# A change to a kernel

A Trainium2 kernel in raw Bass. Each change is traced through the code before it is run; then its result is given, and at the end why.

## The inputs

From the reference program:

~~~python
kernel_name = 'mk_seq_postln_d1_jaxref_r4_b9ac87'
~~~

The reference program's inputs, by name, type and shape:

~~~text
L0_attn_x: float32 [4, 1024, 256]
L0_attn_Wq: float32 [256, 256]
L0_attn_Wk: float32 [256, 256]
L0_attn_Wv: float32 [256, 512]
L0_attn_Wg: float32 [256, 512]
L0_attn_gk_w1: float32 [256, 16]
L0_attn_gk_w2: float32 [16, 256]
L0_attn_gk_b: float32 [256]
L0_attn_Wo: float32 [512, 256]
L0_attn_rms_w: float32 [128]
L0_ffn_w1_w: float32 [1024, 256]
L0_ffn_w1_s: float32 [1024]
L0_ffn_w2_w: float32 [1024, 256]
L0_ffn_w2_s: float32 [1024]
L0_ffn_h1_w: float32 [1024, 1024]
L0_ffn_h1_s: float32 [1024]
L0_ffn_h2_w: float32 [1024, 1024]
L0_ffn_h2_s: float32 [1024]
L0_ffn_w3_w: float32 [256, 1024]
L0_ffn_w3_s: float32 [256]
~~~

## The kernel

This version passes the check below. Parts that the changes do not touch are left out, as marked.

~~~python
import numpy as np
import concourse.bass as bass
from concourse import mybir
from contextlib import ExitStack
F32 = mybir.dt.float32
F32R = mybir.dt.float32r
I32 = mybir.dt.int32
ALU = mybir.AluOpType
ACT = mybir.ActivationFunctionType
AX = mybir.AxisListType.X
P = 128
B, T, D = 4, 1024, 256
H, HK, HV = 4, 64, 128
LR = 16
DV = H * HV
C = 128
NT = T // C
TOK = B * C
KC = D // P
HP = H // 2
G = HP * B
LEVELS = 7
HID = 1024
MC = HID // P
EPS = 1e-5
GATE_NORM = 16.0
NQ = HP * 8
NL = HP * 7
NG = 15
N123 = 2 * KC * HID + MC * D
NH = MC * HID
LOOKS = 4
NCHECK = NT * LOOKS
CW = (N123 + 2 * NH) // NCHECK
def level_masks():
    m = np.zeros((P, LEVELS, 64), np.float32)
    for l in range(LEVELS):
        s = 1 << l
        for col in range(64):
            block = col // s
            m[2 * s * block:2 * s * block + s, l, col] = 1.0
    return m
def build(nc, x, xT, w_attn, w_o, gk1, gk2, gk_b, rms_w, w123, wh1, wh2, s_in, w3_s, consts, level_mask, out):
    ctx = ExitStack()
    with ctx:
        def sem(name):
            return ctx.enter_context(nc.semaphore(name))
        def sb_in(scope):
            return lambda name, shape, dt=F32: scope.enter_context(nc.sbuf_tensor(name, shape, dt))
        sb = sb_in(ctx)
        ps = ctx.enter_context(nc.psum_tensor("ps", [P, 8, 512], F32))
        bank_g = [0, 1, 2]
        bank_x = 3
        bank_o = [4, 5]
# ... lines 55 to 57 left out
        def x1_tile(t):
            return x1[:, bass.ds(t * (B * D), B * D)]
        def x1_row(t, b):
            return x1[:, bass.ds(t * (B * D) + b * D, D)]
# ... lines 62 to 66 left out
        flag_i = sb("flag_i", [P, 1], I32)
# ... lines 68 to 77 left out
        rrms = small[:, 96:112]
        flag_p = small[:, 112:113]
        flag_f = small[:, 113:114]
        unequal = small[:, 120:120 + NCHECK]
# ... lines 82 to 111 left out
        rounded = a_("rounded", [P, CW], F32R)
        stage = a_("stage", [P, 2, CW])
        wo_hi = a_("wo_hi", [P, H, D], F32R)
        wo_lo = a_("wo_lo", [P, H, D], F32R)
        og = a_("og", [P, B, DV])
# ... lines 117 to 124 left out
        def total(l):
            n = C >> l
            if l == 0:
                return decay[:, :, :]
            flat = tot[:, :, :].rearrange("p g c -> p (g c)")
            return flat[:, tot_at[l]:tot_at[l] + G * n].rearrange("p (g n) -> p g n", g=G)
# ... lines 131 to 147 left out
        dw = nc.dram_tensor("dw", [P, N123 + 2 * NH], F32, kind="Internal").ap()
        consts_in = sem("consts_in")
        gates_in = sem("gates_in")
        wqk_in = sem("wqk_in")
        wrest_in = sem("wrest_in")
        copied = sem("copied")
        w123_in = sem("w123_in")
        wh1_in = sem("wh1_in")
        wh2_in = sem("wh2_in")
        stage_in = [sem("stage_in0"), sem("stage_in1")]
        rounded_done = sem("rounded_done")
        checked = sem("checked")
        flag_done = sem("flag_done")
# ... lines 161 to 191 left out
        og_ready = sem("og_ready")
# ... lines 193 to 201 left out
        rrms_done = sem("rrms_done")
# ... lines 203 to 205 left out
        flag_local = sem("flag_local")
        flag_all = sem("flag_all")
# ... lines 208 to 228 left out
        def wait_alone(eng, semaphore, value):
            eng.wait_ge(semaphore, value)
            eng.sem_inc(passed[eng.engine], 1)
        def g_vg(t, j):
            return t * NG + (7 + j)
        def g_next(t, j):
            return t * NG + (15 + j)
        @block.sync
        def _(sp):
# ... lines 238 to 246 left out
            sp.dma_start(rms[:], rms_w.partition_broadcast(P)).then_inc(consts_in, 16)
            sp.dma_start(w3s[:], w3_s.partition_broadcast(P)).then_inc(consts_in, 16)
            sp.dma_start(scales[:], s_in).then_inc(consts_in, 16)
            sp.dma_start(dw[:, 0:N123], w123).then_inc(copied, 16)
            sp.dma_start(dw[:, N123:N123 + NH], wh1).then_inc(copied, 16)
            sp.dma_start(dw[:, N123 + NH:], wh2).then_inc(copied, 16)
            sp.wait_ge(copied, 48)
            sp.dma_start(w123r[:].bitcast(F32), dw[:, 0:N123]).then_inc(w123_in, 16)
            def stage_piece(t, i, free=True):
                if free:
                    sp.wait_ge(checked, t * LOOKS + i - 1)
                sp.dma_start(stage[:, i % 2, :], dw[:, bass.ds(t * LOOKS * CW + i * CW, CW)]).then_inc(stage_in[i % 2], 16)
            def tile_loads(t, more_x=True, first=False):
                stage_piece(t, 0, free=not first)
                stage_piece(t, 1, free=not first)
                if more_x:
                    sp.wait_ge(x_split, t + 1)
                    sp.dma_start(xs[:], xT[bass.ds(t + 1, 1)].rearrange("o p c n -> (o p) c n")).then_inc(x_in, 16)
                if not first:
                    sp.wait_ge(y_out, t * B)
                sp.dma_start(xtok[:], x[:, bass.ds(t * C, C), :].rearrange("b p d -> p b d")).then_inc(xtok_in, 16)
                stage_piece(t, 2)
                stage_piece(t, 3)
            tile_loads(0, first=True)
            with sp.Fori(1, NT - 1) as t:
                tile_loads(t)
            tile_loads(NT - 1, more_x=False)
            sp.wait_ge(g_done, g_vg(NT - 1, 8))
            sp.wait_ge(lev_out, NT * NL)
            sp.dma_start(wh1r[:].bitcast(F32), dw[:, N123:N123 + NH].rearrange("p (c n) -> p c n", c=MC)).then_inc(wh1_in, 16)
            sp.wait_ge(o_done, NT * B)
            sp.dma_start(wh2r[:].bitcast(F32), dw[:, N123 + NH:].rearrange("p (c n) -> p c n", c=MC)).then_inc(wh2_in, 16)
            with sp.Fori(0, NT) as t:
                sp.wait_ge(y2_ready, t + 1)
# ... lines 281 to 284 left out
        def _(pe):
            def split_product(dst, pairs):
                n = 3 * len(pairs)
                i = 0
                for w_hi, w_lo, x_h, x_l in pairs:
                    for a, b in ((w_hi, x_h), (w_hi, x_l), (w_lo, x_h)):
                        last = nc.tensor.matmul(dst, a, b, start=i == 0, stop=i == n - 1)
                        i += 1
                return last
            def feature_group(n, j, t_is_first=False):
                if not (t_is_first and j < 3):
                    pe.wait_ge(g_out, n - 2)
# ... lines 297 to 310 left out
                last.then_inc(g_done, 1)
            def token_group(t, j):
                pe.wait_ge(g_out, g_vg(t, j) - 2)
                b = j % B
                off = 2 * D if j < B else 4 * D
                last = split_product(ps[:, bank_g[(7 + j) % 3], :], [
                    (x_hi[:, c, b * C:(b + 1) * C], x_lo[:, c, b * C:(b + 1) * C],
                     wa_hi[:, c, off:off + DV], wa_lo[:, c, off:off + DV]) for c in range(KC)])
                last.then_inc(g_done, 1)
            def level(t, l, first=False):
                s = 1 << l
                for hp in range(HP):
                    pe.wait_ge(q_ready, t * NQ + HP * l + hp + 1)
                    if l == 0:
                        pe.wait_ge(g_out, t * NG + 7)
                        if not first:
                            pe.wait_ge(st_out, t * B - 1 + hp)
                    else:
                        pe.wait_ge(k_ready, t * NL + HP * (l - 1) + hp + 1)
                        pe.wait_ge(lev_out, t * NL + HP * (l - 1) + hp + 1)
                    for b in range(B):
                        g = hp * B + b
                        right = q2[:, g, :, :].rearrange("p h (n s) -> p h n s", s=2 * s)[:, :, :, s:2 * s]
                        last = nc.tensor.matmul(ps[:, bank_s[hp], b * C:(b + 1) * C], k[:, g, :], right,
                                                start=True, stop=True)
                    last.then_inc(lev_done, 1)
            def diag(t):
                pe.wait_ge(qk_ready, t + 1)
                for g in range(G):
                    last = nc.tensor.matmul(ps[:, bank_x, 2 * g:2 * g + 2], qk[:, g, :], select,
                                            start=True, stop=True)
                last.then_inc(diag_done, 1)
            def transpose_o(t, b):
                if b == 0:
                    pe.wait_ge(diag_out, t + 2)
                else:
                    pe.wait_ge(ogt_lo_out, t * B + b)
                pe.wait_ge(og_ready, t * B + b + 1)
                for h in range(H):
                    last = nc.tensor.transpose(ps[:, bank_x, h * P:(h + 1) * P],
                                               og[:, b, h * P:(h + 1) * P], ident)
                last.then_inc(ogt_done, 1)
            def project_o(t, b):
                pe.wait_ge(ogt_lo_out, t * B + b + 1)
                if b >= 2:
                    pe.wait_ge(y_out, t * B + b - 1)
                split_product(ps[:, bank_o[b % 2], 0:D], [
                    (ogt_hi[:, h, :], ogt_lo[:, h, :], wo_hi[:, h, :], wo_lo[:, h, :])
                    for h in range(H)]).then_inc(wo_done, 1)
# ... lines 360 to 397 left out
            def transpose_x1(src):
                for c in range(KC):
                    for b in range(B):
                        last = nc.tensor.transpose(ps[:, 6 + c, b * C:(b + 1) * C], src(b, c), ident)
                    last.then_inc(tp_done, 1)
            def tile(t, first=False, last=False):
                if first:
                    pe.wait_ge(w_split, 2)
                    pe.wait_ge(consts_in, 5 * 16)
                token_group(t, 0)
                level(t, 0, first)
                diag(t)
                level(t, 1)
                if not first:
                    transpose_o(t - 1, 0)
                token_group(t, 1)
                for b in range(3):
                    level(t, 2 + b)
                    if not first:
                        project_o(t - 1, b)
                        transpose_o(t - 1, b + 1)
                    token_group(t, 2 + b)
                level(t, 5)
                if not first:
                    project_o(t - 1, 3)
                token_group(t, 5)
                level(t, 6)
                token_group(t, 6)
                token_group(t, 7)
                if last:
                    pe.wait_ge(lev_out, NT * NL)
                    transpose_x1(lambda b, c: x1[:, b * D + c * P:b * D + (c + 1) * P])
                    for b in range(B):
                        attend(t, b, first)
                    return
                transpose_k(t)
                nxt = lambda j: feature_group(g_next(t, j), j)
                attend(t, 0, first)
                pe.wait_ge(x_split, t + 2)
                nxt(0)
                new_state(t, 0)
                attend(t, 1, first)
                nxt(1)
                nxt(2)
                new_state(t, 1)
                attend(t, 2, first)
                nxt(3)
                new_state(t, 2)
                attend(t, 3, first)
                nxt(4)
                new_state(t, 3)
                nxt(5)
                nxt(6)
# ... lines 451 to 463 left out
            def ffn(exact):
# ... lines 465 to 474 left out
                def last_heads(b):
                    pe.wait_ge(og_ready, (NT - 1) * B + b + 1)
                    if b == 0:
                        pe.wait_ge(o_out, NT * B)
# ... lines 479 to 484 left out
                def last_project(b):
                    pe.wait_ge(ogt_lo_out, (NT - 1) * B + b + 1)
                    if b:
                        pe.wait_ge(y_out, (NT - 1) * B + b)
                    split_product(ps[:, bank_o[1], 0:D], [
                        (ogt_hi[:, h, :], ogt_lo[:, h, :], wo_hi[:, h, :], wo_lo[:, h, :])
                        for h in range(H)]).then_inc(wo_done, 1)
                def ffn_tile(t, first=False, last=False):
                    for m in range(MC):
                        if m >= 3:
                            pe.wait_ge(ha_ready, t * MC + m - 2)
                        elif first and m == 0:
                            pe.wait_ge(g_out, NT * NG)
                            pe.wait_ge(diag_out, NT)
                            pe.wait_ge(ogt_lo_out, (NT - 1) * B)
                        elif m < 2 and not first:
                            pe.wait_ge(gelu_done, t * 2 * MC - 2 + 2 * m)
                        def ready(c):
                            if m == 0:
                                pe.wait_ge(tp_lo, t * KC + c + 1)
                        bank = pair_1[m % 3]
                        product(ps[:, bank, :], w1r, x1t_hi, x1t_lo, m, ready)
                        product(ps[:, bank + 1, :], w2r, x1t_hi, x1t_lo, m,
                                lambda c: None).then_inc(f1_done, 1)
                        if first and 2 <= m < 6:
                            last_project(m - 2)
                        if first and 1 <= m < 5:
                            last_heads(m - 1)
                    if first:
                        pe.wait_ge(wh1_in, 16)
                    for m in range(MC):
                        if m < 4:
                            pe.wait_ge(ha_ready, t * MC + MC - 1 + m // 2)
                        else:
                            pe.wait_ge(gelu_done, t * 2 * MC + m - 3)
                        def ready(c):
                            if m == 0:
                                pe.wait_ge(lo_ready, t * 3 * MC + c + 1)
                        product(ps[:, m % 4, :], wh1r, ha_hi, ha_lo, m, ready).then_inc(f23_done, 1)
                    if first:
                        pe.wait_ge(wh2_in, 16)
                    for m in range(MC):
                        pe.wait_ge(gelu_done, t * 2 * MC + MC + m - 3)
                        def ready(c):
                            if m == 0:
                                pe.wait_ge(lo_ready, t * 3 * MC + MC + c + 1)
                        product(ps[:, m % 4, :], wh2r, hb_hi, hb_lo, m, ready).then_inc(f23_done, 1)
                    if not last:
                        pe.wait_ge(xcur_ready, t + 1)
                        transpose_x1(lambda b, c: xcur[:, b, c * P:(c + 1) * P])
                    if first:
                        pe.wait_ge(y_out, NT * B)
                    for b in range(B):
                        if not (first and b < 2):
                            pe.wait_ge(f4_out, t * B + b - 1)
                        i = 0
                        for c in range(MC):
                            if b == 0:
                                pe.wait_ge(lo_ready, t * 3 * MC + 2 * MC + c + 1)
                            for half in (ha_hi, ha_lo):
                                mm = nc.tensor.matmul(
                                    ps[:, 4 + b % 2, 0:D], as_is(half[:, c, b * C:(b + 1) * C]),
                                    as_is(w3r[:, c, :]), start=i == 0, stop=i == 2 * MC - 1)
                                i += 1
                        mm.then_inc(f4_done, 1)
# ... lines 550 to 553 left out
            pe.wait_ge(w123_in, 16)
            pe.wait_ge(flag_done, 1)
            odd_weights = pe.value_load(flag_i[0:1, 0:1], min_val=0, max_val=1)
            with pe.If(odd_weights == 0):
# ... lines 558 to 561 left out
        def _(act):
            chain = [0]
            def evacuate(n, j, dst, func, **kw):
                act.wait_ge(g_done, n + 1)
                nc.scalar.activation(dst, ps[0:dst.shape[0], bank_g[j % 3], :], func, **kw).then_inc(g_out, 1)
            def half(hp):
                return slice(hp * B, (hp + 1) * B)
            def feature_out(n, j, t=None):
                if j == 0:
                    if t is not None:
                        act.wait_ge(x1_done, t)
                    evacuate(n, j, r_sb, ACT.Copy)
                elif j < 3:
                    evacuate(n, j, gl[:, half(j - 1), :].rearrange("p b c -> p (b c)"), ACT.Identity,
                             bias=gkb_sb[:, j - 1:j])
                elif j < 5:
                    evacuate(n, j, q[:, half(j - 3), :].rearrange("p b c -> p (b c)"), ACT.Copy,
                             scale=HK ** -0.5)
                else:
                    evacuate(n, j, k[:, half(j - 5), :].rearrange("p b c -> p (b c)"), ACT.Copy)
            def softplus(t, n, first=False):
                act.preload_act_table_set("natural_log_exp_and_others")
                act.wait_ge(g_out, n)
                if not first:
                    act.wait_ge(diag_done, t)
                nc.scalar.activation(ex[:], gl[:], ACT.Abs).then_inc(act_chain, 1)
                act.wait_ge(act_chain, t * 2 + 1)
                nc.scalar.activation(ex[:], ex[:], ACT.Exp, scale=-1.0).then_inc(act_chain, 1)
                act.wait_ge(act_chain, t * 2 + 2)
                nc.scalar.activation(ex[:], ex[:], ACT.Ln, bias=1.0).then_inc(ln_g, 1)
            def decays(t):
                act.wait_ge(neg_g, t + 1)
                nc.scalar.activation(decay[:], ex[:], ACT.Exp, scale=1.0 / GATE_NORM).then_inc(decay_ready, 1)
            def hi_o(t, b):
                act.wait_ge(ogt_done, t * B + b + 1)
                nc.scalar.activation(ogt_hi[:].rearrange("p h c -> p (h c)"), ps[:, bank_x, :],
                                     ACT.Copy).then_inc(ogt_hi_out, 1)
            def v_out(t, b):
                evacuate(g_vg(t, b), 7 + b, v[:, b, :], ACT.Copy)
            def gate_out(t, b):
                evacuate(g_vg(t, 4 + b), 11 + b, gate[:, b, :], ACT.Silu)
            def square(t, b):
                act.wait_ge(o_done, t * B + b + 1)
                if b:
                    act.wait_ge(o_out, t * B + b)
                nc.scalar.activation(sq[:], ps[:, bank_o[b % 2], :], ACT.Square).then_inc(sq_done, 1)
            def x1_hi(t):
                for c in range(KC):
                    act.wait_ge(tp_done, t * KC + c + 1)
                    nc.scalar.activation(x1t_hi[:, c, :], ps[:, 6 + c, :], ACT.Copy).then_inc(tp_hi, 1)
            def root_heads(t):
                act.wait_ge(rms_in, t + 1)
                nc.scalar.activation(sroot, smean, ACT.Sqrt).then_inc(rms_root, 1)
            def tile(t, first=False, last=False):
                v_out(t, 0)
                if not first:
                    root_heads(t - 1)
                    hi_o(t - 1, 0)
                for b in range(1, 4):
                    v_out(t, b)
                    if not first:
                        hi_o(t - 1, b)
                for b in range(4):
                    gate_out(t, b)
                if not first:
                    act.wait_ge(ln_in, t)
                    nc.scalar.activation(sdev, vare, ACT.Sqrt).then_inc(ln_root, 1)
                if last:
                    x1_hi(0)
                    for b in range(B):
                        square(t, b)
                    return
                for hp in range(HP):
                    act.wait_ge(kt_done, t * HP + hp + 1)
                    nc.scalar.activation(kt[:, half(hp), :].rearrange("p b c -> p (b c)"),
                                         ps[:, bank_s[hp], :], ACT.Copy).then_inc(kt_out, 1)
                nxt = lambda j: feature_out(g_next(t, j), j, None if first else t)
                square(t, 0)
                nxt(0)
                square(t, 1)
                nxt(1)
                nxt(2)
                softplus(t + 1, g_next(t, 3))
                square(t, 2)
                nxt(3)
                decays(t + 1)
                square(t, 3)
                nxt(4)
                nxt(5)
                nxt(6)
            act.wait_ge(gates_in, 3 * 16)
            for j in range(3):
                feature_out(j, j)
            softplus(0, 3, first=True)
            for j in range(3, 7):
                feature_out(j, j)
# ... lines 658 to 662 left out
            def hi_part(t, m):
                act.wait_ge(ha_ready, t * MC + m + 1)
                nc.scalar.activation(ha_hi[:, m, :], hf[:, m % 2, :], ACT.Copy).then_inc(hi1_ready, 1)
            def gelu(t, layer, m):
                j = layer * MC + m
                act.wait_ge(f23_done, t * 2 * MC + (j - MC) + 1)
                act.wait_ge(lo_ready, t * 3 * MC + j - 1)
                nc.scalar.activation(hf[:, m % 2, :], ps[:, m % 4, :], ACT.Gelu,
                                     scale=scales[:, layer + 1, m:m + 1]).then_inc(gelu_done, 1)
            def last_heads_hi(b):
                act.wait_ge(ogt_done, (NT - 1) * B + b + 1)
                nc.scalar.activation(ogt_hi[:].rearrange("p h c -> p (h c)"), ps[:, bank_o[0], :],
                                     ACT.Copy).then_inc(ogt_hi_out, 1)
            def root_y2(n):
                act.wait_ge(ln2_in, n)
                nc.scalar.activation(sdev, vare, ACT.Sqrt).then_inc(ln2_root, 1)
            def ffn_tile(t, first=False, last=False):
                for m in range(MC):
                    act.wait_ge(f1_done, t * MC + m + 1)
                    if not (first and m < 2):
                        act.wait_ge(ha_ready, t * MC + m - 1)
                    nc.scalar.activation(sil[:, m % 2, :], ps[:, pair_1[m % 3], :], ACT.Silu,
                                         scale=scales[:, 0, m:m + 1]).then_inc(sil_done, 1)
                    if m:
                        hi_part(t, m - 1)
                    if first and 2 <= m < 6:
                        last_heads_hi(m - 2)
                hi_part(t, MC - 1)
                if first:
                    act.wait_ge(ln_in, NT)
                    nc.scalar.activation(sdev, vare, ACT.Sqrt).then_inc(ln_root, 1)
                else:
                    root_y2(t)
                for m in range(MC):
                    gelu(t, 1, m)
                for m in range(MC):
                    gelu(t, 2, m)
                if not last:
                    x1_hi(t + 1)
# ... lines 702 to 708 left out
        def _(dve):
            def split_x(t):
                dve.wait_ge(x_in, t * 16 + 16)
                nc.vector.tensor_copy(x_hi[:], xs[:]).then_inc(xh_done, 1)
                dve.wait_ge(xh_done, t + 1)
                nc.vector.tensor_tensor(x_lo[:], xs[:], x_hi[:].bitcast(F32), ALU.subtract).then_inc(x_split, 1)
            def start_q(t, hp, n_q):
# ... lines 716 to 721 left out
                op.then_inc(q_ready, 1)
            def level(t, l, first=False):
                s = 1 << l
                n = C // (2 * s)
                for hp in range(HP):
                    gs = slice(hp * B, (hp + 1) * B)
                    dve.wait_ge(lev_done, t * NL + HP * l + hp + 1)
                    dve.wait_ge(q_ready, t * NQ + HP * l + hp + 1)
                    if l or hp or not first:
                        dve.wait_ge(lev_out, t * NL + HP * l + hp)
                    if l == 1:
                        dve.wait_ge(diag_out, t + 1)
                    if l:
                        dve.wait_ge(tot_ready, t * LEVELS + l)
                    for par in range(2):
                        rows = slice(par * HK, (par + 1) * HK)
                        left = total(l)[rows, gs].rearrange("p g (n two) -> p g n two", two=2)[:, :, :, 0:1]
                        right = q2[rows, gs, par, :].rearrange("p g (n s) -> p g n s", s=2 * s)[:, :, :, s:2 * s]
                        op = nc.vector.tensor_tensor(right, right, left.to_broadcast([HK, B, n, s]), ALU.mult)
                    op.then_inc(q_ready, 1)
                    dst = att[:, gs, :, :].rearrange("p g h (n s) -> p (g h) n s", s=2 * s)[:, :, :, s:2 * s]
                    src = ps[:, bank_s[hp], :].rearrange("p (g n s) -> p g n s", n=n, s=s)
                    msk = masks[:, l, :].bitcast(I32).rearrange("p (o n s) -> p o n s", o=1, s=s)
                    nc.vector.copy_predicated(dst, msk.to_broadcast([P, 2 * B, n, s]), src).then_inc(lev_out, 1)
            def diagonal(t):
                dve.wait_ge(lev_out, t * NL + HP)
                wait_alone(dve, diag_done, t + 1)
                src = ps[:, bank_x, 0:2 * G].rearrange("p (g o) -> p g o", o=1)
                msk = ident.bitcast(I32).rearrange("p (o c) -> p o c", o=1)
                nc.vector.copy_predicated(att[:].rearrange("p g h c -> p (g h) c"),
                                          msk.to_broadcast([P, 2 * G, C]),
                                          src.to_broadcast([P, 2 * G, C])).then_inc(diag_out, 1)
            def normed_heads(t):
                dve.wait_ge(rms_root, t + 1)
                nc.vector.reciprocal(rrms, sroot).then_inc(rrms_done, 1)
                dve.wait_ge(rrms_done, t + 1)
                for b in range(B):
                    o_h = og[:, b, :].rearrange("p (h n) -> p h n", h=H)
                    sc = rrms[:, b * H:(b + 1) * H].rearrange("p (h o) -> p h o", o=1)
                    nc.vector.tensor_tensor(o_h, o_h, sc.to_broadcast([P, H, HV]), ALU.mult).then_inc(og_ready, 1)
            def lo_o(t, b):
                dve.wait_ge(ogt_hi_out, t * B + b + 1)
                nc.vector.tensor_tensor(ogt_lo[:].rearrange("p h c -> p (h c)"), ps[:, bank_x, :],
                                        ogt_hi[:].bitcast(F32).rearrange("p h c -> p (h c)"),
                                        ALU.subtract).then_inc(ogt_lo_out, 1)
            def residual(t, b, bank=None):
                if b == 0:
                    dve.wait_ge(xtok_in, t * 16 + 16)
                dve.wait_ge(wo_done, t * B + b + 1)
                bank = bank_o[b % 2] if bank is None else bank
                nc.vector.tensor_tensor(y[:, b, :], ps[:, bank, 0:D], xtok[:, b, :],
                                        ALU.add).then_inc(y_out, 1)
                dve.wait_ge(y_out, t * B + b + 1)
                nc.vector.bn_stats(stats[:, b, :], y[:, b, :]).then_inc(st_stats, 1)
                wait_alone(dve, st_stats, t * B + b + 1)
                nc.vector.bn_aggr(mv[:, b, :], stats[:, b, :]).then_inc(st_aggr, 1)
            def var_eps(n_aggr, done):
                dve.wait_ge(st_aggr, n_aggr)
                nc.vector.tensor_scalar(vare, mv[:, :, 1:2].rearrange("p b o -> p (b o)"), EPS, None,
                                        ALU.add).then_inc(done, 1)
            def norm_rows(src, dst, n_root, root, last_sem, n_rstd):
                dve.wait_ge(root, n_root)
                nc.vector.reciprocal(rstd, sdev).then_inc(rstd_done, 1)
                dve.wait_ge(rstd_done, n_rstd)
                for b in range(B):
                    op = nc.vector.tensor_scalar(dst(b), src(b), mv[:, b, 0:1], rstd[:, b:b + 1],
                                                 ALU.subtract, ALU.mult)
                op.then_inc(last_sem, 1)
            def finish_x1(t):
                norm_rows(lambda b: y[:, b, :], lambda b: x1_row(t, b), t + 1, ln_root, x1_done, t + 1)
            def neg_gate(t):
                dve.wait_ge(ln_g, t + 1)
                nc.vector.scalar_tensor_tensor(ex[:], gl[:], 0.0, ex[:], ALU.min, ALU.subtract).then_inc(neg_g, 1)
            def heads_out(t, b):
                dve.wait_ge(gw_ready, t * B + b + 1)
                dve.wait_ge(sq_done, t * B + b + 1)
                nc.vector.tensor_tensor(og[:, b, :], ps[:, bank_o[b % 2], :], gate[:, b, :], ALU.mult)
                nc.vector.tensor_reduce(ssum[:, b * H:(b + 1) * H], sq[:].rearrange("p (h n) -> p h n", h=H),
                                        AX, ALU.add).then_inc(o_out, 1)
            def state_out(t, b):
                dve.wait_ge(st_done, t * B + b + 1)
# ... lines 803 to 813 left out
            def head_means(t):
                dve.wait_ge(o_out, t * B + B)
                nc.vector.tensor_scalar(smean, ssum, 1.0 / HV, EPS, ALU.mult, ALU.add).then_inc(rms_in, 1)
            def x1_lo(t):
                for c in range(KC):
                    dve.wait_ge(tp_hi, t * KC + c + 1)
                    nc.vector.tensor_tensor(x1t_lo[:, c, :], ps[:, 6 + c, :], x1t_hi[:, c, :].bitcast(F32),
                                            ALU.subtract).then_inc(tp_lo, 1)
            def look(t, i):
                dve.wait_ge(rounded_done, t * LOOKS + i + 1)
                nc.vector.scalar_tensor_tensor(rounded[:].bitcast(F32), stage[:, i % 2, :], 1.0,
                                               rounded[:].bitcast(F32), ALU.mult, ALU.not_equal,
                                               accum_out=unequal[:, bass.ds(t * LOOKS + i, 1)]).then_inc(checked, 1)
            def tile(t, first=False, last=False):
                level(t, 0, first)
                if not first:
                    normed_heads(t - 1)
                diagonal(t)
                level(t, 1)
                if not first:
                    lo_o(t - 1, 0)
                for b in range(3):
                    level(t, 2 + b)
                    if not first:
                        residual(t - 1, b)
                        lo_o(t - 1, b + 1)
                level(t, 5)
                look(t, 0)
                if not first:
                    residual(t - 1, 3)
                    var_eps(t * B, ln_in)
                level(t, 6)
                if not last:
                    dve.wait_ge(g_done, g_vg(t, 8))
                    split_x(t + 1)
                if not first:
                    finish_x1(t - 1)
                if last:
                    x1_lo(0)
                    for b in range(B):
                        heads_out(t, b)
                        if b + 1 < LOOKS:
                            look(t, b + 1)
                    head_means(t)
                    return
                heads_out(t, 0)
                state_out(t, 0)
                look(t, 1)
                heads_out(t, 1)
                state_out(t, 1)
                neg_gate(t + 1)
                look(t, 2)
                heads_out(t, 2)
                state_out(t, 2)
                dve.wait_ge(o_done, t * B + B)
                start_q(t + 1, 0, g_next(t, 4))
                state_out(t, 3)
                start_q(t + 1, 1, g_next(t, 5))
                heads_out(t, 3)
                head_means(t)
                look(t, 3)
# ... lines 875 to 897 left out
            tile(0, first=True)
            with dve.Fori(1, NT - 1) as t:
                tile(t)
            tile(NT - 1, last=True)
            dve.wait_ge(checked, NCHECK)
            nc.vector.tensor_reduce(flag_p, unequal, AX, ALU.max).then_inc(flag_local, 1)
            dve.wait_ge(flag_all, 1)
            nc.vector.tensor_scalar(flag_i[:], flag_f, 0.0, None, ALU.is_gt).then_inc(flag_done, 1)
            def lo_part(t, layer, m):
                dst = (ha_lo, hb_lo, ha_lo)[layer]
                hi = (ha_hi, hb_hi, ha_hi)[layer]
                if layer == 0:
                    dve.wait_ge(hi1_ready, t * MC + m + 1)
                else:
                    n = t * 2 * MC + (layer - 1) * MC + m + 1
                    dve.wait_ge(gelu_done, n)
                    nc.vector.tensor_copy(hi[:, m, :], hf[:, m % 2, :]).then_inc(hi23_ready, 1)
                    dve.wait_ge(hi23_ready, n)
                nc.vector.tensor_tensor(dst[:, m, :], hf[:, m % 2, :], hi[:, m, :].bitcast(F32),
                                        ALU.subtract).then_inc(lo_ready, 1)
            def last_heads_lo(b):
                dve.wait_ge(ogt_hi_out, (NT - 1) * B + b + 1)
                nc.vector.tensor_tensor(ogt_lo[:].rearrange("p h c -> p (h c)"), ps[:, bank_o[0], :],
                                        ogt_hi[:].bitcast(F32).rearrange("p h c -> p (h c)"),
                                        ALU.subtract).then_inc(ogt_lo_out, 1)
            def norm_y2(t):
                norm_rows(lambda b: xcur[:, b, :], lambda b: x1_row(t, b), t + 1, ln2_root, y2_ready, t + (NT + 1))
            def ffn_tile(t, first=False, last=False):
                for m in range(MC):
                    dve.wait_ge(sil_done, t * MC + m + 1)
                    if m >= 2 or not first:
                        dve.wait_ge(lo_ready, t * 3 * MC + m - 1)
                    nc.vector.scalar_tensor_tensor(hf[:, m % 2, :], ps[:, pair_1[m % 3] + 1, :],
                                                   scales[:, 1, m:m + 1], sil[:, m % 2, :], ALU.mult,
                                                   ALU.mult).then_inc(ha_ready, 1)
                    if m:
                        lo_part(t, 0, m - 1)
                    if first and m == 0:
                        normed_heads(NT - 1)
                    if first and 3 <= m < 7:
                        residual(NT - 1, m - 3, bank_o[1])
                    if first and 2 <= m < 6:
                        last_heads_lo(m - 2)
                lo_part(t, 0, MC - 1)
                if first:
                    var_eps(NT * B, ln_in)
                    finish_x1(NT - 1)
                    dve.wait_ge(x1_done, NT)
                else:
                    norm_y2(t - 1)
                for layer in (1, 2):
                    for m in range(MC):
                        lo_part(t, layer, m)
                if not last:
                    x1_lo(t + 1)
                for b in range(B):
                    dve.wait_ge(f4_done, t * B + b + 1)
                    nc.vector.tensor_tensor(xcur[:, b, :], ps[:, 4 + b % 2, 0:D], w3s[:], ALU.mult).then_inc(f4_out, 1)
                    dve.wait_ge(f4_out, t * B + b + 1)
                    nc.vector.tensor_tensor(xcur[:, b, :], xcur[:, b, :], x1_row(t, b), ALU.add).then_inc(res2, 1)
                    dve.wait_ge(res2, t * B + b + 1)
                    nc.vector.bn_stats(stats[:, b, :], xcur[:, b, :]).then_inc(st_stats, 1)
                    wait_alone(dve, st_stats, t * B + (NT * B + b + 1))
                    nc.vector.bn_aggr(mv[:, b, :], stats[:, b, :]).then_inc(st_aggr, 1)
                var_eps(t * B + (NT * B + B), ln2_in)
# ... lines 963 to 968 left out
        def _(pool):
            nc.gpsimd.memset(gk1_hi[:].bitcast(F32), 0.0)
            nc.gpsimd.memset(gk1_lo[:].bitcast(F32), 0.0).then_inc(zeroed, 1)
            nc.gpsimd.memset(q2[:], 0.0).then_inc(zeroed, 1)
            nc.gpsimd.memset(att[:], 0.0).then_inc(zeroed, 1)
            nc.gpsimd.memset(state[:], 0.0).then_inc(zeroed, 1)
            pool.wait_ge(consts_in, 5 * 16)
            def totals(t, l):
                if l == 1:
                    pool.wait_ge(decay_ready, t + 1)
                else:
                    pool.wait_ge(tot_ready, t * LEVELS + (l - 1))
                pairs = total(l - 1).rearrange("p g (n two) -> p g n two", two=2)
                dst = total(l).rearrange("p g (n o) -> p g n o", o=1)
                nc.gpsimd.tensor_tensor(dst, pairs[:, :, :, 0:1], pairs[:, :, :, 1:2],
                                        ALU.mult).then_inc(tot_ready, 1)
            def level(t, l):
                s = 1 << l
                n = C // (2 * s)
                right = total(l).rearrange("p g (n two) -> p g n two", two=2)[:, :, :, 1:2]
                left = k[:].rearrange("p g (n s) -> p g n s", s=2 * s)[:, :, :, 0:s]
                for hp in range(HP):
                    gs = slice(hp * B, (hp + 1) * B)
                    pool.wait_ge(lev_done, t * NL + HP * l + hp + 1)
                    if l:
                        pool.wait_ge(k_ready, t * NL + HP * (l - 1) + hp + 1)
                        pool.wait_ge(tot_ready, t * LEVELS + l)
                    else:
                        pool.wait_ge(qk_ready, t + 1)
                    nc.gpsimd.tensor_tensor(left[:, gs], left[:, gs], right[:, gs].to_broadcast([P, B, n, s]),
                                            ALU.mult).then_inc(k_ready, 1)
            def round_piece(t, i, free=True):
                wait_alone(pool, stage_in[i % 2], t * (LOOKS // 2 * 16) + (i // 2 + 1) * 16)
                if free:
                    wait_alone(pool, checked, t * LOOKS + i)
                nc.gpsimd.tensor_copy(rounded[:], stage[:, i % 2, :]).then_inc(rounded_done, 1)
            def tile(t, first=False, last=False):
                totals(t, 1)
                pool.wait_ge(g_out, t * NG + 7)
                pool.wait_ge(decay_ready, t + 1)
                nc.gpsimd.tensor_tensor(qk[:], q[:], k[:], ALU.mult).then_inc(qk_ready, 1)
                for l in range(LEVELS - last):
                    level(t, l)
                    if l + 2 <= LEVELS - last:
                        totals(t, l + 2)
                    if l == 4:
                        round_piece(t, 0, free=not first)
                for b in range(B):
                    pool.wait_ge(g_out, g_vg(t, 4 + b) + 1)
                    g_h = gate[:, b, :].rearrange("p (h n) -> p h n", h=H)
                    w_h = rms[:].rearrange("p (o n) -> p o n", o=1)
                    nc.gpsimd.tensor_tensor(g_h, g_h, w_h.to_broadcast([P, H, HV]), ALU.mult).then_inc(gw_ready, 1)
                for i in range(1, LOOKS):
                    round_piece(t, i)
            tile(0, first=True)
            with pool.Fori(1, NT - 1) as t:
                tile(t)
            tile(NT - 1, last=True)
            pool.wait_ge(flag_local, 1)
            nc.gpsimd.partition_all_reduce(flag_f, flag_p, P, bass.bass_isa.ReduceOp.max).then_inc(flag_all, 1)
            def copy_x1(t):
                nc.gpsimd.tensor_copy(xcur[:].rearrange("p b d -> p (b d)"), x1_tile(t)).then_inc(xcur_ready, 1)
            wait_alone(pool, x1_done, 2)
            copy_x1(1)
            with pool.Fori(2, NT) as t:
                wait_alone(pool, y2_ready, t - 1)
                copy_x1(t)
_OUTS = [((B, T, D), "float32")]
def kernel(**inputs):
# ... lines 1038 to 1040 left out
    def rows(w, chunks):
        return w.reshape(chunks, P, -1).transpose(1, 0, 2)
# ... lines 1043 to 1069 left out
    for name, v in sent.items():
        v = np.ascontiguousarray(v)
        arrays[f"in_{name}"] = v
        args.append(nc.dram_tensor(f"in_{name}", v.shape, mybir.dt.from_np(v.dtype), kind="ExternalInput").ap())
    for i, (shape, dtype) in enumerate(_OUTS):
        args.append(nc.dram_tensor(f"out_{i}", shape, mybir.dt.from_np(np.dtype(dtype)), kind="ExternalOutput").ap())
# ... lines 1076 to 1079 left out
~~~

## The check

Each version is built for the chip and then run in the instruction-level simulator with its race detector on. The run must end, and the outputs must be finite and agree with the reference within bounds. A version can fail by a data race, a semaphore race, a deadlock, NaN or inf, wrong values, a read of memory that it has not written, or a refusal by the build. The simulator fills memory that was never written with NaN and refuses most reads of bytes that still belong to an earlier tile. The race detector takes semaphore waits and drains, with what follows from them, as order. Queue order serves between TensorE's matmuls and transposes, except in the row-tile case below; on another engine it does not order a compute instruction's write after an earlier compute instruction's read, whatever the distance. It also counts as data races, when nothing orders them, two engines on one PSUM bank and 32-partition quadrant, reads included; two matmuls from different row tiles of one tiling mode into one bank and quadrant; and two Pool instructions in which different Q7 cores both read or both write the same 16 partitions, the cores being counted from each operand's start partition. A wait on an engine's compute instruction covers its earlier compute instructions. Most reads of SBUF or PSUM bytes last written under another tensor's name are refused, padding included.

## Change 1, to the kernel above

~~~diff
--- before.py
+++ after.py
@@ -150,7 +150,8 @@
         gates_in = sem("gates_in")
         wqk_in = sem("wqk_in")
         wrest_in = sem("wrest_in")
-        copied = sem("copied")
+        w123_copied = sem("w123_copied")
+        wh_copied = sem("wh_copied")
         w123_in = sem("w123_in")
         wh1_in = sem("wh1_in")
         wh2_in = sem("wh2_in")
@@ -247,11 +248,11 @@
             sp.dma_start(rms[:], rms_w.partition_broadcast(P)).then_inc(consts_in, 16)
             sp.dma_start(w3s[:], w3_s.partition_broadcast(P)).then_inc(consts_in, 16)
             sp.dma_start(scales[:], s_in).then_inc(consts_in, 16)
-            sp.dma_start(dw[:, 0:N123], w123).then_inc(copied, 16)
-            sp.dma_start(dw[:, N123:N123 + NH], wh1).then_inc(copied, 16)
-            sp.dma_start(dw[:, N123 + NH:], wh2).then_inc(copied, 16)
-            sp.wait_ge(copied, 48)
+            sp.dma_start(dw[:, 0:N123], w123).then_inc(w123_copied, 16)
+            sp.wait_ge(w123_copied, 16)
             sp.dma_start(w123r[:].bitcast(F32), dw[:, 0:N123]).then_inc(w123_in, 16)
+            sp.dma_start(dw[:, N123:N123 + NH], wh1).then_inc(wh_copied, 16)
+            sp.dma_start(dw[:, N123 + NH:], wh2).then_inc(wh_copied, 16)
             def stage_piece(t, i, free=True):
                 if free:
                     sp.wait_ge(checked, t * LOOKS + i - 1)
@@ -268,6 +269,7 @@
                 stage_piece(t, 2)
                 stage_piece(t, 3)
             tile_loads(0, first=True)
+            sp.wait_ge(wh_copied, 32)
             with sp.Fori(1, NT - 1) as t:
                 tile_loads(t)
             tile_loads(NT - 1, more_x=False)
@@ -407,16 +409,18 @@
                 token_group(t, 0)
                 level(t, 0, first)
                 diag(t)
+                token_group(t, 1)
                 level(t, 1)
                 if not first:
                     transpose_o(t - 1, 0)
-                token_group(t, 1)
+                token_group(t, 2)
                 for b in range(3):
                     level(t, 2 + b)
                     if not first:
                         project_o(t - 1, b)
                         transpose_o(t - 1, b + 1)
-                    token_group(t, 2 + b)
+                    if b < 2:
+                        token_group(t, 3 + b)
                 level(t, 5)
                 if not first:
                     project_o(t - 1, 3)
@@ -612,16 +616,39 @@
             def root_heads(t):
                 act.wait_ge(rms_in, t + 1)
                 nc.scalar.activation(sroot, smean, ACT.Sqrt).then_inc(rms_root, 1)
+            def normed_heads(t):
+                act.wait_ge(rrms_done, t + 1)
+                for b in range(B):
+                    for h in range(H):
+                        o_h = og[:, b, h * HV:(h + 1) * HV]
+                        op = nc.scalar.activation(o_h, o_h, ACT.Copy, scale=rrms[:, b * H + h:b * H + h + 1])
+                    op.then_inc(og_ready, 1)
+            def round_piece(t, i, first=False):
+                act.wait_ge(stage_in[i % 2], t * (LOOKS // 2 * 16) + (i // 2 + 1) * 16)
+                if not first:
+                    act.wait_ge(checked, t * LOOKS + i)
+                nc.scalar.activation(rounded[:], stage[:, i % 2, :], ACT.Copy).then_inc(rounded_done, 1)
             def tile(t, first=False, last=False):
                 v_out(t, 0)
                 if not first:
                     root_heads(t - 1)
+                    normed_heads(t - 1)
+                v_out(t, 1)
+                if last:
+                    round_piece(t, 0)
+                if not first:
                     hi_o(t - 1, 0)
+                v_out(t, 2)
                 for b in range(1, 4):
-                    v_out(t, b)
                     if not first:
                         hi_o(t - 1, b)
-                for b in range(4):
+                    if b < 3:
+                        (v_out if b == 1 else gate_out)(t, 3 if b == 1 else 0)
+                    if last:
+                        round_piece(t, b)
+                if not last:
+                    round_piece(t, 0, first)
+                for b in range(1, 4):
                     gate_out(t, b)
                 if not first:
                     act.wait_ge(ln_in, t)
@@ -638,6 +665,7 @@
                 nxt = lambda j: feature_out(g_next(t, j), j, None if first else t)
                 square(t, 0)
                 nxt(0)
+                round_piece(t, 1)
                 square(t, 1)
                 nxt(1)
                 nxt(2)
@@ -647,8 +675,10 @@
                 decays(t + 1)
                 square(t, 3)
                 nxt(4)
+                round_piece(t, 2)
                 nxt(5)
                 nxt(6)
+                round_piece(t, 3)
             act.wait_ge(gates_in, 3 * 16)
             for j in range(3):
                 feature_out(j, j)
@@ -678,6 +708,8 @@
                 nc.scalar.activation(sdev, vare, ACT.Sqrt).then_inc(ln2_root, 1)
             def ffn_tile(t, first=False, last=False):
                 for m in range(MC):
+                    if first and 2 <= m < 6:
+                        last_heads_hi(m - 2)
                     act.wait_ge(f1_done, t * MC + m + 1)
                     if not (first and m < 2):
                         act.wait_ge(ha_ready, t * MC + m - 1)
@@ -685,8 +717,6 @@
                                          scale=scales[:, 0, m:m + 1]).then_inc(sil_done, 1)
                     if m:
                         hi_part(t, m - 1)
-                    if first and 2 <= m < 6:
-                        last_heads_hi(m - 2)
                 hi_part(t, MC - 1)
                 if first:
                     act.wait_ge(ln_in, NT)
@@ -751,9 +781,10 @@
                 nc.vector.copy_predicated(att[:].rearrange("p g h c -> p (g h) c"),
                                           msk.to_broadcast([P, 2 * G, C]),
                                           src.to_broadcast([P, 2 * G, C])).then_inc(diag_out, 1)
-            def normed_heads(t):
+            def inverse_roots(t):
                 dve.wait_ge(rms_root, t + 1)
                 nc.vector.reciprocal(rrms, sroot).then_inc(rrms_done, 1)
+            def normed_heads(t):
                 dve.wait_ge(rrms_done, t + 1)
                 for b in range(B):
                     o_h = og[:, b, :].rearrange("p (h n) -> p h n", h=H)
@@ -819,17 +850,24 @@
                     dve.wait_ge(tp_hi, t * KC + c + 1)
                     nc.vector.tensor_tensor(x1t_lo[:, c, :], ps[:, 6 + c, :], x1t_hi[:, c, :].bitcast(F32),
                                             ALU.subtract).then_inc(tp_lo, 1)
+            def flag():
+                dve.wait_ge(checked, NCHECK)
+                nc.vector.tensor_reduce(flag_p, unequal, AX, ALU.max).then_inc(flag_local, 1)
+                dve.wait_ge(flag_all, 1)
+                nc.vector.tensor_scalar(flag_i[:], flag_f, 0.0, None, ALU.is_gt).then_inc(flag_done, 1)
             def look(t, i):
                 dve.wait_ge(rounded_done, t * LOOKS + i + 1)
                 nc.vector.scalar_tensor_tensor(rounded[:].bitcast(F32), stage[:, i % 2, :], 1.0,
                                                rounded[:].bitcast(F32), ALU.mult, ALU.not_equal,
                                                accum_out=unequal[:, bass.ds(t * LOOKS + i, 1)]).then_inc(checked, 1)
             def tile(t, first=False, last=False):
+                if not first:
+                    inverse_roots(t - 1)
                 level(t, 0, first)
-                if not first:
-                    normed_heads(t - 1)
                 diagonal(t)
                 level(t, 1)
+                if last:
+                    look(t, 0)
                 if not first:
                     lo_o(t - 1, 0)
                 for b in range(3):
@@ -837,13 +875,18 @@
                     if not first:
                         residual(t - 1, b)
                         lo_o(t - 1, b + 1)
+                    if last:
+                        look(t, b + 1)
                 level(t, 5)
-                look(t, 0)
+                if not last:
+                    look(t, 0)
                 if not first:
                     residual(t - 1, 3)
                     var_eps(t * B, ln_in)
                 level(t, 6)
-                if not last:
+                if last:
+                    flag()
+                else:
                     dve.wait_ge(g_done, g_vg(t, 8))
                     split_x(t + 1)
                 if not first:
@@ -852,8 +895,6 @@
                     x1_lo(0)
                     for b in range(B):
                         heads_out(t, b)
-                        if b + 1 < LOOKS:
-                            look(t, b + 1)
                     head_means(t)
                     return
                 heads_out(t, 0)
@@ -899,10 +940,6 @@
             with dve.Fori(1, NT - 1) as t:
                 tile(t)
             tile(NT - 1, last=True)
-            dve.wait_ge(checked, NCHECK)
-            nc.vector.tensor_reduce(flag_p, unequal, AX, ALU.max).then_inc(flag_local, 1)
-            dve.wait_ge(flag_all, 1)
-            nc.vector.tensor_scalar(flag_i[:], flag_f, 0.0, None, ALU.is_gt).then_inc(flag_done, 1)
             def lo_part(t, layer, m):
                 dst = (ha_lo, hb_lo, ha_lo)[layer]
                 hi = (ha_hi, hb_hi, ha_hi)[layer]
@@ -924,6 +961,10 @@
                 norm_rows(lambda b: xcur[:, b, :], lambda b: x1_row(t, b), t + 1, ln2_root, y2_ready, t + (NT + 1))
             def ffn_tile(t, first=False, last=False):
                 for m in range(MC):
+                    if first and 3 <= m < 7:
+                        residual(NT - 1, m - 3, bank_o[1])
+                    if first and 2 <= m < 6:
+                        last_heads_lo(m - 2)
                     dve.wait_ge(sil_done, t * MC + m + 1)
                     if m >= 2 or not first:
                         dve.wait_ge(lo_ready, t * 3 * MC + m - 1)
@@ -933,11 +974,8 @@
                     if m:
                         lo_part(t, 0, m - 1)
                     if first and m == 0:
+                        inverse_roots(NT - 1)
                         normed_heads(NT - 1)
-                    if first and 3 <= m < 7:
-                        residual(NT - 1, m - 3, bank_o[1])
-                    if first and 2 <= m < 6:
-                        last_heads_lo(m - 2)
                 lo_part(t, 0, MC - 1)
                 if first:
                     var_eps(NT * B, ln_in)
@@ -997,12 +1035,7 @@
                         pool.wait_ge(qk_ready, t + 1)
                     nc.gpsimd.tensor_tensor(left[:, gs], left[:, gs], right[:, gs].to_broadcast([P, B, n, s]),
                                             ALU.mult).then_inc(k_ready, 1)
-            def round_piece(t, i, free=True):
-                wait_alone(pool, stage_in[i % 2], t * (LOOKS // 2 * 16) + (i // 2 + 1) * 16)
-                if free:
-                    wait_alone(pool, checked, t * LOOKS + i)
-                nc.gpsimd.tensor_copy(rounded[:], stage[:, i % 2, :]).then_inc(rounded_done, 1)
-            def tile(t, first=False, last=False):
+            def tile(t, last=False):
                 totals(t, 1)
                 pool.wait_ge(g_out, t * NG + 7)
                 pool.wait_ge(decay_ready, t + 1)
@@ -1011,21 +1044,17 @@
                     level(t, l)
                     if l + 2 <= LEVELS - last:
                         totals(t, l + 2)
-                    if l == 4:
-                        round_piece(t, 0, free=not first)
+                if last:
+                    pool.wait_ge(flag_local, 1)
+                    nc.gpsimd.partition_all_reduce(flag_f, flag_p, P, bass.bass_isa.ReduceOp.max).then_inc(flag_all, 1)
                 for b in range(B):
                     pool.wait_ge(g_out, g_vg(t, 4 + b) + 1)
                     g_h = gate[:, b, :].rearrange("p (h n) -> p h n", h=H)
                     w_h = rms[:].rearrange("p (o n) -> p o n", o=1)
                     nc.gpsimd.tensor_tensor(g_h, g_h, w_h.to_broadcast([P, H, HV]), ALU.mult).then_inc(gw_ready, 1)
-                for i in range(1, LOOKS):
-                    round_piece(t, i)
-            tile(0, first=True)
-            with pool.Fori(1, NT - 1) as t:
+            with pool.Fori(0, NT - 1) as t:
                 tile(t)
             tile(NT - 1, last=True)
-            pool.wait_ge(flag_local, 1)
-            nc.gpsimd.partition_all_reduce(flag_f, flag_p, P, bass.bass_isa.ReduceOp.max).then_inc(flag_all, 1)
             def copy_x1(t):
                 nc.gpsimd.tensor_copy(xcur[:].rearrange("p b d -> p (b d)"), x1_tile(t)).then_inc(xcur_ready, 1)
             wait_alone(pool, x1_done, 2)
~~~

### Trace

1. Hunks in order.
 - Semaphores: `copied` becomes `w123_copied` and `wh_copied`.
 - SP: `w123r` loads after the first copy; the two wh copies follow; `wait_ge(wh_copied, 32)` sits after tile 0's loads.
 - PE: token groups 1 to 4 are issued earlier; banks 0 to 2, `g_done`.
 - ACT: gains `normed_heads` (`og`, `rrms`, `og_ready`) and `round_piece` (`stage`, `rounded`, `rounded_done`), and reorders v, hi_o and gate evacuations. `last_heads_hi` moves earlier.
 - DVE: `inverse_roots` is split off and goes to the head of the tile. `flag()` moves into the last tile. The last tile's looks move up, look 0 to ahead of the level loop and looks 1 to 3 into it. `residual` and `last_heads_lo` move earlier in `ffn_tile`.
 - Pool: loses `round_piece`; the all-reduce moves before the last gate products.

2. SP copies. N123 = 2·2·1024 + 8·256 = 6144, NH = 8192, CW = 22528/32 = 704. Tile 0's pieces read `dw` columns 0 to 2816, all inside the w123 copy, which `sp.wait_ge(w123_copied, 16)` covers. Later tiles and the `wh1r`/`wh2r` loads come after `sp.wait_ge(wh_copied, 32)`. Waiting for the sum of both transfers is sound; the Trainium skill warns only against intermediate counts.

3. PE order. The sequence of token groups is still 0, 1, 2, then 3 and 4 inside the loop for b = 0 and 1, then 5, 6, 7. Group 2 waits `g_out >= 15t + 7` and group 3 waits 15t + 8, which is v_out(0). ACT evacuates v0, v1, v2, v3, gate 0, gates 1 to 3, the same order. Banks rotate by (7+j)%3 on both sides. The counts agree.

4. ACT `normed_heads(t-1)`. Does anything write `og` or `rrms` without order? ACT waits `rrms_done >= t`; that DVE reciprocal follows `heads_out` of tile t-1 on DVE, so both `og` and `rrms` are covered. The next reciprocal waits `rms_root`, whose root follows these reads on ACT. DVE rewrites `og` only after `lo_o`, which waits `ogt_hi_out`, later on ACT. The scale operand is a [P, 1] SBUF column, which the Trainium skill's ScalarE page allows as a pointer operand.

5. `og_ready` is now incremented by ACT for 28 counts and by DVE for the last 4. DVE's last increments follow `rms_root` number 8, which follows ACT's 28 increments. That order holds.

6. `rounded` and `stage` data. ACT writes `rounded` after `checked >= 4t + i`, and DVE's look waits `rounded_done`. SP refills a slot after the look that used it. The data order holds; what remains is whether the new queue positions can progress.

7. First tile, t = 0, piece 2. The DVE lines, unchanged by the diff, run `heads_out(t, 0)`, `state_out(t, 0)`, `look(t, 1)`, `heads_out(t, 1)`, `state_out(t, 1)`, `neg_gate(t + 1)`, `look(t, 2)`, `heads_out(t, 2)`. The ACT lines run `square(t, 0)`, `nxt(0)`, `round_piece(t, 1)`, `square(t, 1)`, `nxt(1)`, `nxt(2)`, `softplus`, `square(t, 2)`, `nxt(3)`, `decays`, `square(t, 3)`, `nxt(4)`, `round_piece(t, 2)`.
 Piece 1: ACT reaches it after square 0, which does not wait on `o_out`; `look(0, 1)` then needs rounded_done 2. Piece 0 was rounded ahead of gates 1 to 3. That passes.
 Piece 2: `look(0, 2)` holds DVE at `dve.wait_ge(rounded_done, 3)`. Only `round_piece(0, 2)` on ACT supplies the third increment.

8. Can ACT reach it? In front of it on ACT stands `square(0, 3)`, with `if b: act.wait_ge(o_out, t * B + b)`, that is `o_out >= 3`. The only increment of `o_out` in the printed lines is the end of `heads_out`. DVE has then run heads_out(0, 0) and heads_out(0, 1), so `o_out` is 2. The third is `heads_out(0, 2)`, placed after `look(0, 2)` on DVE.
 ACT waits for DVE's heads_out(0, 2); DVE waits for ACT's round_piece(0, 2). In the version before, Pool rounded and Pool had no wait on `o_out`, so the cycle is new.

9. Could hidden lines break it? The deciding lines are `square`, `heads_out`, `look`, `round_piece` and the two tile bodies, all printed. The omitted parts of state_out and start_q would have to increment `o_out`, whose numbering (`o_out >= t*B + B` in `head_means`) leaves no room for extra counts. Waits stand in program order on each engine's instruction stream.

10. Last tile, a second place. DVE calls `look(7, 2)` after `residual(6, 1)`, in the loop for b = 1. Piece 2 must be loaded by SP, whose `tile_loads(7)` first does `sp.wait_ge(y_out, t * B)` = 28 before xtok and `stage_piece(t, 2)`. At that point `y_out` is 26; residual(6, 2) and residual(6, 3) come after the look. ACT's `round_piece(7, 2)` needs stage_in[0] at 7·32 + 32 = 256 and only 240 has arrived. This is an independent cycle: DVE waits on ACT, ACT on SP, SP on DVE.

11. Remaining places, briefly. `flag()` waits `flag_all`; Pool issues the all-reduce after its levels and before the gate products, and its inputs come from looks only, so it adds no cycle of its own. In `ffn_tile`, `last_heads_hi(0)` at m = 2 waits for PE's last_heads(0), issued at PE's m = 1, so it can be met.

12. Weighing. The data accesses examined are ordered; the queue positions are not satisfiable. The cycle of steps 7 and 8 arises in tile 0 on every schedule and is met first; the one in step 10 would follow in the last tile. The forecast is a deadlock between ACT at `square(0, 3)` and DVE at `look(0, 2)`.

Verdict before the run: it deadlocks (chance of passing: 3 in 100).

### Result

The version deadlocked.

~~~text
DeadlockException: Deadlock detected!
simulate(): machine quiescent with 20 timeline(s) still parked — deadlock:
  Core 0: DVE waits for ACT, ACT waits for DVE.
  The program has branches, so an instruction said to be still to come may never run.
  Core 0: DVE is stuck at I-5228 (TensorScalarPtr, kernel.py:860): rounded_done (Sem111) is 2 and must be >= 3. ACT I-4409 (Activation, kernel.py:630) wo
~~~

## Trying a fix

Steps 7 and 8 found it: DVE I-5228 is `look(0, 2)`, with `rounded_done` 2 of 3; ACT I-4409, where the message is cut, sits at line 630, `round_piece`'s activation. Step 10's second cycle, from the last tile's early looks, is mended too.

~~~diff
--- before.py
+++ after.py
@@ -264,9 +264,9 @@
                     sp.wait_ge(x_split, t + 1)
                     sp.dma_start(xs[:], xT[bass.ds(t + 1, 1)].rearrange("o p c n -> (o p) c n")).then_inc(x_in, 16)
+                stage_piece(t, 2)
+                stage_piece(t, 3)
                 if not first:
                     sp.wait_ge(y_out, t * B)
                 sp.dma_start(xtok[:], x[:, bass.ds(t * C, C), :].rearrange("b p d -> p b d")).then_inc(xtok_in, 16)
-                stage_piece(t, 2)
-                stage_piece(t, 3)
             tile_loads(0, first=True)
             sp.wait_ge(wh_copied, 32)
@@ -674,7 +674,7 @@
                 nxt(3)
                 decays(t + 1)
+                round_piece(t, 2)
                 square(t, 3)
                 nxt(4)
-                round_piece(t, 2)
                 nxt(5)
                 nxt(6)
~~~

Ahead of `square(t, 3)`, `round_piece(t, 2)` no longer needs `heads_out(t, 2)`, and after `decays(t + 1)`, `neg_g` already puts `look(t, 1)` behind. Pieces 2 and 3 now wait only for looks; `xtok` comes later but is read in the next tile or `ffn_tile`. Counts are unchanged. The main risk is a hidden race: Pool now reaches `copy_x1(1)` without waiting for the last `heads_out`, and the placement of `xcur` is not printed. Chance of passing: 74 in 100.

The patched version passed the check.

The pass confirms that both patched queues progress in the simulator; it was not run on a chip. The cycle is cured, but the SP hunk, which no run tested alone, orders more than needed: every `xtok` load now follows piece 3, hence `look(t, 1)`, though only the last tile had the second cycle. "now wait only for looks" is false where `more_x` holds: `sp.wait_ge(x_split, t + 1)` stands ahead too.

## Why change 1 failed

Waits stand in each engine's program order, so an increment placed behind a wait cannot help to meet that wait. In the passing kernel Pool rounded: its `round_piece` waits for `stage_in` and `checked`, and no Pool wait printed ahead of it is on `o_out`, so the `look` and `square` lines could stand as they do.

A chip would hang as well; the Trainium skill's page on hangs lists an unsatisfiable set of semaphore waits as a usual cause. No chip was run.

The trace in hindsight. Steps 7 and 8 decided it; both counts hold when recounted. In the patched version the last `o_out` wait ahead of `round_piece(0, 2)` is that of `square(0, 2)`, for 2, which `heads_out(0, 1)` gives before `look(0, 2)`.

Step 10's second cycle also recounts, but no run shows it, since tile 0 stops first. The patched version does not have it: `stage_piece(t, 2)` and `stage_piece(t, 3)` come before the `y_out` wait.

Step 5 leans partly on the left-out ACT line that issues the last root. The patched version keeps the orders of steps 3 to 5, which its pass supports in the simulator only.

To carry over. When work, or a wait for it, moves within an engine's queue or to another's, list every wait ahead of the work, follow each through the engines that must meet it, and check that none needs an increment which is issued only after that work is received; do this for the first, a middle and the last trip.
